# A change to a kernel

A Trainium2 kernel in Tile. Each change is traced through the code before it is run; then its result is given, and at the end why.

## The kernel

This version passes the check below.

~~~python
from contextlib import ExitStack
import concourse.bass as bass
import concourse.tile as tile
from concourse import mybir
from concourse.bass import ts
from concourse.masks import make_identity
from concourse._compat import with_exitstack
F32 = mybir.dt.float32
FR = mybir.dt.float32r
BF = mybir.dt.bfloat16
I32 = mybir.dt.int32
AF = mybir.ActivationFunctionType
ALU = mybir.AluOpType
AX = mybir.AxisListType
PSUM = bass.MemoryType.PSUM
TB = 384
@with_exitstack
def xattn_moe_kernel(
    ctx: ExitStack,
    tc: tile.TileContext,
    x: bass.AP,
    context: bass.AP,
    w_q: bass.AP,
    w_k: bass.AP,
    w_v: bass.AP,
    w_o: bass.AP,
    b_o: bass.AP,
    gate: bass.AP,
    W1: bass.AP,
    b1: bass.AP,
    W2: bass.AP,
    b2: bass.AP,
    out: bass.AP,
):
    nc = tc.nc
    P = 128
    B, S, D = x.shape
    C = context.shape[2]
    INNER = w_q.shape[1]
    DH = 64
    E, _, H = W1.shape
    G = 4
    NG = B // G
    T = G * S
    ND = D // P
    CB = C - P
    NI = INNER // P
    NH = H // P
    SCALE = DH ** -0.5
    EPS = 1e-5
    NTOK = B * S
    REG = NTOK + TB
    NB = (2 * NTOK + E * (TB - 1)) // TB
    NBA = 6
    NT = TB // P
    RW = D + E + 1
    TOK = D + E
    keep = ctx.enter_context(tc.tile_pool(name="keep", bufs=1))
    slots = nc.dram_tensor("slots", (E * REG + TB, RW), F32, kind="Internal").ap()
    ident = keep.tile([P, P], F32, name="ident")
    make_identity(nc, ident)
    b1T = keep.tile([P, NH, E], F32, name="b1T")
    free = keep.tile([P, E], F32, name="free")
    for e in range(E):
        nc.gpsimd.memset(free[:, e : e + 1], float(e * REG))
    empty = keep.tile([P, NT, RW], F32, name="empty")
    nc.gpsimd.memset(empty, 0.0)
    emptyi = keep.tile([P, NT], I32, name="emptyi")
    nc.gpsimd.iota(emptyi, pattern=[[1, NT]], base=NTOK, channel_multiplier=NT)
    nc.vector.tensor_copy(empty[:, :, TOK], emptyi)
    nc.sync.dma_start(out=slots[E * REG :].rearrange("(p i) d -> p i d", i=NT), in_=empty)
    nc.sync.dma_start(
        out=out[NTOK:].rearrange("(p i) d -> p i d", i=NT), in_=empty[:, :, 0:D]
    )
    small = ctx.enter_context(tc.tile_pool(name="small", bufs=2))
    rows = ctx.enter_context(tc.tile_pool(name="rows", bufs=1))
    order = keep.tile([P, G, E], F32, name="order")
    for e in range(E):
        nc.gpsimd.memset(order[:, :, e : e + 1], float(E - e))
    ones = keep.tile([P, P], BF, name="ones")
    nc.vector.memset(ones, 1.0)
    tri = keep.tile([P, P], BF, name="tri")
    nc.gpsimd.affine_select(
        out=tri, in_=ones, pattern=[[1, P]], compare_op=ALU.is_gt, fill=0.0, base=0, channel_multiplier=-1
    )
    toki = keep.tile([P, NG * G], I32, name="toki")
    nc.gpsimd.iota(toki, pattern=[[P, NG * G]], base=0, channel_multiplier=1)
    tok = keep.tile([P, NG * G], F32, name="tok")
    nc.vector.tensor_copy(tok, toki)
    half = keep.tile([P, G], F32, name="half")
    nc.gpsimd.memset(half, -0.5)
    wg = keep.tile([P, ND, E], F32, name="wg")
    nc.sync.dma_start(out=wg, in_=gate.rearrange("(c p) e -> p c e", p=P))
    def layernorm(xs, dst, name):
        mv = small.tile([P, G, 2], F32, tag="mv", name=f"mv_{name}")
        for t in range(G):
            st = small.tile([P, 6], F32, tag="st", name=f"st_{name}_{t}")
            nc.vector.bn_stats(st, xs[:, t, :])
            nc.vector.bn_aggr(mv[:, t, :], st)
        rs = small.tile([P, G], F32, tag="rs", name=f"rs_{name}")
        nc.vector.tensor_scalar(rs, mv[:, :, 1], EPS, None, ALU.add)
        nc.gpsimd.tensor_tensor(rs, rs, half, ALU.pow)
        for t in range(G):
            nc.vector.tensor_scalar(
                dst[:, t, 0:D], xs[:, t, :], mv[:, t, 0:1], rs[:, t : t + 1], ALU.subtract, ALU.mult
            )
    def flat(p):
        return p.rearrange("p t s -> p (t s)")
    def best(g, n, score):
        m = small.tile([P, G], F32, tag="m", name=f"m{n}_{g}")
        nc.vector.tensor_reduce(m, score, AX.X, ALU.max)
        key = small.tile([P, G, E], F32, tag="key", name=f"key{n}_{g}")
        nc.vector.tensor_tensor(key, score, m.unsqueeze(2).to_broadcast([P, G, E]), ALU.is_equal)
        nc.vector.tensor_tensor(key, key, order, ALU.mult)
        km = small.tile([P, G], F32, tag="km", name=f"km{n}_{g}")
        nc.vector.tensor_reduce(km, key, AX.X, ALU.max)
        hot = small.tile([P, G, E], F32, tag=f"hot{n}", name=f"hot{n}_{g}")
        nc.vector.tensor_tensor(hot, key, km.unsqueeze(2).to_broadcast([P, G, E]), ALU.is_equal)
        return hot
    def dispatch(g, xs, ps_tr, ps_o):
        row = rows.tile([P, G, RW], F32, tag="row", name=f"row_{g}")
        layernorm(xs, row, f"f{g}")
        nc.scalar.dma_start(
            out=out[g * T : (g + 1) * T].rearrange("(t p) d -> p t d", p=P), in_=xs
        )
        yield
        nT = rows.tile([P, ND, T], F32, tag="nT", name=f"nT_{g}")
        for c in range(ND):
            pt = ps_tr[0].tile([P, G, P], F32, tag=ps_tr[1], name=f"np_{g}_{c}")
            for t in range(G):
                nc.tensor.transpose(pt[:, t, :], row[:, t, ts(c, P)], ident)
            nc.scalar.copy(nT[:, c], flat(pt))
        yield
        pg = ps_o[0].tile([P, G, E], F32, tag=ps_o[1], name=f"pg_{g}")
        for t in range(G):
            for c in range(ND):
                nc.tensor.matmul(
                    pg[:, t, :], nT[:, c, ts(t, P)], wg[:, c, :], start=(c == 0), stop=(c == ND - 1)
                )
        yield
        m = small.tile([P, G], F32, tag="gm", name=f"gm_{g}")
        nc.vector.tensor_reduce(m, pg, AX.X, ALU.max)
        raw = small.tile([P, G, E], F32, tag="praw", name=f"praw_{g}")
        nc.vector.tensor_tensor(raw, pg, m.unsqueeze(2).to_broadcast([P, G, E]), ALU.subtract)
        nc.scalar.activation(raw, raw, AF.Exp)
        s = small.tile([P, G], F32, tag="gs", name=f"gs_{g}")
        nc.vector.tensor_reduce(s, raw, AX.X, ALU.add)
        nc.vector.reciprocal(s, s)
        nc.vector.tensor_tensor(raw, raw, s.unsqueeze(2).to_broadcast([P, G, E]), ALU.mult)
        hot1 = best(g, 1, raw)
        rest = small.tile([P, G, E], F32, tag="rest", name=f"rest_{g}")
        nc.vector.scalar_tensor_tensor(rest, hot1, -2.0, raw, ALU.mult, ALU.add)
        hot2 = best(g, 2, rest)
        both = small.tile([P, G + 1, E], BF, tag="both", name=f"both_{g}")
        nc.gpsimd.memset(both[:, G], 0.0)
        nc.vector.tensor_tensor(both[:, 0:G], hot1, hot2, ALU.add)
        yield
        pr = ps_o[0].tile([P, G + 1, E], F32, tag=ps_o[1], name=f"pr_{g}")
        nc.tensor.matmul(pr, tri, both, start=True, stop=False)
        for t in range(1, G + 1):
            last = t == G
            nc.tensor.matmul(pr[:, t:, :], ones, both[:, : G + 1 - t, :], start=False, stop=last)
        slot = small.tile([P, G, E], F32, tag="slot", name=f"slot_{g}")
        nc.vector.tensor_tensor(
            slot, pr[:, 0:G, :], free.unsqueeze(1).to_broadcast([P, G, E]), ALU.add
        )
        nc.vector.tensor_tensor(free, pr[:, G, :], free, ALU.add)
        nc.vector.tensor_tensor(raw, raw, both[:, 0:G], ALU.mult)
        nc.vector.tensor_reduce(s, raw, AX.X, ALU.add)
        nc.vector.tensor_scalar(s, s, 1e-12, None, ALU.max)
        nc.vector.reciprocal(s, s)
        nc.vector.tensor_tensor(
            row[:, :, D : D + E], raw, s.unsqueeze(2).to_broadcast([P, G, E]), ALU.mult
        )
        nc.vector.tensor_copy(row[:, :, TOK], tok[:, ts(g, G)])
        yield
        sel = small.tile([P, 2, G], F32, tag="sel", name=f"sel_{g}")
        for n, hot in ((0, hot1), (1, hot2)):
            nc.vector.tensor_tensor(hot, hot, slot, ALU.mult)
            nc.vector.tensor_reduce(sel[:, n, :], hot, AX.X, ALU.add)
        idx = small.tile([P, 2, G], I32, tag="idx", name=f"idx_{g}")
        nc.vector.tensor_copy(idx, sel)
        for t in range(G):
            for n in range(2):
                d = nc.gpsimd.indirect_dma_start(
                    out=slots,
                    out_offset=bass.IndirectOffsetOnAxis(ap=idx[:, n, t : t + 1], axis=0),
                    in_=row[:, t, :],
                    in_offset=None,
                )
                tc.add_to_no_dep_group("dispatch", d.ins)
                tc.declare_no_dep(d.ins, group="dispatch", reason="each token and choice has its own slot")
    with ExitStack() as ctx1:
        const = ctx1.enter_context(tc.tile_pool(name="const", bufs=1))
        xpool = ctx1.enter_context(tc.tile_pool(name="xpool", bufs=2))
        one = ctx1.enter_context(tc.tile_pool(name="one", bufs=1))
        two = ctx1.enter_context(tc.tile_pool(name="two", bufs=2))
        ps_mm = ctx1.enter_context(tc.tile_pool(name="ps_mm", bufs=4, space=PSUM))
        ps_sc = ctx1.enter_context(tc.tile_pool(name="ps_sc", bufs=1, space=PSUM))
        ps_tr = ctx1.enter_context(tc.tile_pool(name="ps_tr", bufs=2, space=PSUM))
        def load_x(g):
            xs = xpool.tile([P, G, D], F32, tag="x", name=f"x_{g}")
            nc.sync.dma_start(out=xs, in_=x[g * G : (g + 1) * G].rearrange("b p d -> p b d"))
            return xs
        def load_context(g):
            cs = xpool.tile([P, G, 2 * P], F32, tag="ctx", name=f"ctx_{g}", bufs=1)
            src = context[g * G : (g + 1) * G].rearrange("b p d -> p b d")
            nc.sync.dma_start(out=cs[:, :, 0:C], in_=src)
            nc.sync.dma_start(out=cs[:, :, C : C + CB], in_=src[:, :, P:C])
            return cs
        xin, cin = {0: load_x(0)}, {0: load_context(0)}
        def halves(dst_hi, dst_lo, src, scale=1.0):
            nc.scalar.mul(dst_hi, src, scale)
            nc.vector.scalar_tensor_tensor(dst_lo, src, scale, dst_hi.bitcast(F32), ALU.mult, ALU.subtract)
        wq_hi = const.tile([P, ND, INNER], FR, name="wq_hi")
        wq_lo = const.tile([P, ND, INNER], FR, name="wq_lo")
        for c in range(ND):
            raw = two.tile([P, INNER], F32, tag="at", bufs=3, name=f"wq_{c}")
            nc.sync.dma_start(out=raw, in_=w_q[ts(c, P)])
            halves(wq_hi[:, c], wq_lo[:, c], raw, SCALE)
        wkv = []
        for n, w in (("k", w_k), ("v", w_v)):
            a_hi = const.tile([P, INNER], FR, name=f"w{n}a_hi")
            a_lo = const.tile([P, INNER], FR, name=f"w{n}a_lo")
            b_hi = const.tile([P, INNER], FR, name=f"w{n}b_hi")
            b_lo = const.tile([CB, INNER], FR, name=f"w{n}b_lo")
            raw = two.tile([P, INNER], F32, tag="at", bufs=3, name=f"w{n}_a")
            nc.scalar.dma_start(out=raw, in_=w[0:P])
            halves(a_hi, a_lo, raw)
            raw = two.tile([P, INNER], F32, tag="at", bufs=3, name=f"w{n}_b")
            nc.scalar.dma_start(out=raw[0:CB], in_=w[P:C])
            nc.scalar.dma_start(out=raw[CB : 2 * CB], in_=w[P:C])
            nc.scalar.copy(b_hi, raw)
            nc.vector.tensor_tensor(b_lo, raw[0:CB], b_hi.bitcast(F32)[0:CB], ALU.subtract)
            wkv.append((a_hi, a_lo, b_hi, b_lo))
        wk, wv = wkv
        wo_hi = const.tile([P, NI, D], FR, name="wo_hi")
        wo_lo = const.tile([P, NI, D], FR, name="wo_lo")
        wov = w_o.rearrange("(c p) n -> p c n", p=P)
        for c in range(2):
            raw = two.tile([P, NI // 2, D], F32, tag="at", bufs=3, name=f"wo_{c}")
            nc.sync.dma_start(out=raw, in_=wov[:, ts(c, NI // 2)])
            halves(wo_hi[:, ts(c, NI // 2)], wo_lo[:, ts(c, NI // 2)], raw)
        bo = const.tile([P, D], F32, name="bo")
        nc.sync.dma_start(out=bo, in_=b_o.partition_broadcast(P))
        b1r = const.tile([E * NH, P], F32, name="b1r")
        nc.sync.dma_start(out=b1r, in_=b1.rearrange("e (c p) -> (e c) p", p=P))
        b1p = ps_mm.tile([P, E, NH], F32, tag="mm", name="b1p")
        nc.tensor.transpose(b1p.rearrange("p e n -> p (e n)"), b1r, ident[: E * NH, : E * NH])
        nc.vector.tensor_copy(b1T, b1p.rearrange("p e n -> p n e"))
        def context_side(g):
            cs = cin.pop(g)
            pt = ps_tr.tile([P, G, P], F32, tag="tr", name=f"cap_{g}")
            for t in range(G):
                nc.tensor.transpose(pt[:, t, :], cs[:, t, 0:P], ident)
            a_hi = two.tile([P, T], FR, tag="ca_hi", name=f"ca_hi_{g}")
            nc.scalar.copy(a_hi, flat(pt))
            a_lo = two.tile([P, T], FR, tag="ca_lo", name=f"ca_lo_{g}")
            nc.vector.tensor_tensor(a_lo, flat(pt), a_hi.bitcast(F32), ALU.subtract)
            pt = ps_tr.tile([P, G, P], F32, tag="tr", name=f"cbp_{g}")
            for t in range(G):
                nc.tensor.transpose(pt[:, t, :], cs[:, t, P : 2 * P], ident)
            b = two.tile([P, T], FR, tag="cb", name=f"cb_{g}")
            nc.scalar.copy(b, flat(pt))
            nc.vector.tensor_tensor(b[CB:P], flat(pt)[CB:P], b.bitcast(F32)[CB:P], ALU.subtract)
            return a_hi, a_lo, b
        def normalised(g):
            xs = xin[g]
            xn = one.tile([P, G, D], F32, tag="xn", name=f"xn_{g}")
            layernorm(xs, xn, f"a{g}")
            nc.gpsimd.tensor_tensor(xs, xs, bo.unsqueeze(1).to_broadcast([P, G, D]), ALU.add)
            return xn
        def query_side(g, xn):
            hi = two.tile([P, ND, T], FR, tag="x_hi", name=f"x_hi_{g}")
            lo = two.tile([P, ND, T], FR, tag="x_lo", name=f"x_lo_{g}")
            def parts():
                for c in range(ND):
                    pt = ps_tr.tile([P, G, P], F32, tag="tr", name=f"xp_{g}_{c}")
                    for t in range(G):
                        nc.tensor.transpose(pt[:, t, :], xn[:, t, ts(c, P)], ident)
                    nc.scalar.copy(hi[:, c], flat(pt))
                    nc.vector.tensor_tensor(lo[:, c], flat(pt), hi[:, c].bitcast(F32), ALU.subtract)
                    yield
            return (hi, lo), parts()
        def context_terms(c, w, cols_c, cols_w):
            a_hi, a_lo, b = c
            wa_hi, wa_lo, wb_hi, wb_lo = w
            return [
                (a_hi[:, cols_c], wa_hi[:, cols_w]),
                (a_lo[:, cols_c], wa_hi[:, cols_w]),
                (a_hi[:, cols_c], wa_lo[:, cols_w]),
                (b[:, cols_c], wb_hi[:, cols_w]),
                (b[0:CB, cols_c], wb_lo[:, cols_w]),
            ]
        def values(g, n, t, c):
            u = n * G + t
            v = one.tile([P, 512], F32, tag=f"v{n}{t}", name=f"v_{g}_{n}_{t}")
            pv = ps_mm.tile([P, 512], F32, tag="mm", name=f"pv_{g}_{u}")
            terms = context_terms(c, wv, ts(t, P), ts(n, 512))
            for k, (a, w) in enumerate(terms):
                nc.tensor.matmul(pv, a, w, start=(k == 0), stop=(k == len(terms) - 1))
            if t % 2 == 0:
                nc.vector.tensor_copy(v, pv)
            else:
                nc.scalar.copy(v, pv)
            vs[n, t] = v
        def projections(g, i, xT, c):
            hi, lo = xT
            pq = ps_mm.tile([P, T], F32, tag="mm", name=f"pq_{g}_{i}")
            terms = []
            for k in range(ND):
                terms += [
                    (wq_hi[:, k, ts(i, P)], hi[:, k]),
                    (wq_hi[:, k, ts(i, P)], lo[:, k]),
                    (wq_lo[:, k, ts(i, P)], hi[:, k]),
                ]
            for k, (w, a) in enumerate(terms):
                nc.tensor.matmul(pq, w, a, start=(k == 0), stop=(k == len(terms) - 1))
            qT = two.tile([P, T], F32, tag="qT", name=f"qT_{g}_{i}")
            nc.vector.tensor_copy(qT, pq)
            pk = ps_mm.tile([P, T], F32, tag="mm", name=f"pk_{g}_{i}")
            terms = context_terms(c, wk, slice(0, T), ts(i, P))
            for k, (a, w) in enumerate(terms):
                nc.tensor.matmul(pk, w, a, start=(k == 0), stop=(k == len(terms) - 1))
            kT = two.tile([P, T], F32, tag="kT", name=f"kT_{g}_{i}")
            nc.vector.tensor_copy(kT, pk)
            return qT, kT
        def scores(g, i, qT, kT):
            sc = ps_sc.tile([P, 2, G, S], F32, tag="sc", name=f"sc_{g}_{i}")
            for h in range(2):
                for t in range(G):
                    nc.tensor.matmul(
                        sc[:, h, t, :], qT[ts(h, DH), ts(t, P)], kT[ts(h, DH), ts(t, P)], start=True, stop=True
                    )
            scf = sc.rearrange("p h t k -> p (h t) k")
            mx = small.tile([P, 2 * G], F32, tag="mx", name=f"mx_{g}_{i}")
            nc.vector.tensor_reduce(mx, scf, AX.X, ALU.max, negate=True)
            at = two.tile([P, 2 * G, S], F32, tag="at", bufs=3, name=f"at_{g}_{i}")
            for k in range(2 * G):
                nc.scalar.activation(at[:, k, :], scf[:, k, :], AF.Exp, bias=mx[:, k : k + 1])
            sm = small.tile([P, 2 * G], F32, tag="sm", name=f"sm_{g}_{i}")
            nc.vector.tensor_reduce(sm, at, AX.X, ALU.add)
            rc = small.tile([P, 2 * G], F32, tag="rc", name=f"rc_{g}_{i}")
            nc.vector.reciprocal(rc, sm)
            nc.gpsimd.tensor_tensor(at, at, rc.unsqueeze(2).to_broadcast([P, 2 * G, S]), ALU.mult)
            return at
        def turn(g, i, at):
            aT = []
            for h in range(2):
                pt = ps_tr.tile([P, G, S], F32, tag="tr", name=f"atp_{g}_{i}_{h}")
                for t in range(G):
                    nc.tensor.transpose(pt[:, t, :], at[:, h * G + t, :], ident)
                a = two.tile([P, G, S], F32, tag="aT", name=f"aT_{g}_{i}_{h}")
                nc.scalar.copy(a, pt)
                aT.append(a)
            return aT
        def mix(g, i, aT):
            col = i * P % 512
            po = ps_mm.tile([P, T], F32, tag="mm", name=f"av_{g}_{i}")
            for t in range(G):
                for h in range(2):
                    nc.tensor.matmul(
                        po[ts(h, DH), ts(t, P)],
                        vs[i * P // 512, t][:, col + h * DH : col + (h + 1) * DH],
                        aT[h][:, t, :],
                        start=True,
                        stop=True,
                    )
            hi = one.tile([P, T], FR, tag=f"o_hi{i}", name=f"o_hi_{g}_{i}")
            nc.scalar.copy(hi, po)
            lo = one.tile([P, T], FR, tag=f"o_lo{i}", name=f"o_lo_{g}_{i}")
            nc.vector.tensor_tensor(lo, po, hi.bitcast(F32), ALU.subtract)
            return hi, lo
        def project(g, oT, xs):
            for t in range(G):
                po = ps_mm.tile([P, D], F32, tag="mm", name=f"po_{g}_{t}")
                for i in range(NI):
                    hi, lo = oT[i]
                    terms = [(hi, wo_hi), (hi, wo_lo), (lo, wo_hi)]
                    for k, (a, w) in enumerate(terms):
                        nc.tensor.matmul(
                            po, a[:, ts(t, P)], w[:, i], start=(i + k == 0), stop=(i == NI - 1 and k == 2)
                        )
                nc.vector.tensor_tensor(xs[:, t, :], po, xs[:, t, :], ALU.add)
        NJ = NG * NI
        cT, xT, vs, qk, at = {}, {}, {}, {}, {}
        cT[0] = context_side(0)
        xT[0], parts = query_side(0, normalised(0))
        for _ in parts:
            pass
        for i in range(3):
            qk[i] = projections(0, i, xT[0], cT[0])
            if i < 2:
                at[i] = scores(0, i, *qk.pop(i))
        for t in range(G):
            values(0, 0, t, cT[0])
        oT = []
        routing = None
        for j in range(NJ):
            g, i = divmod(j, NI)
            more = g + 1 < NG
            aT = turn(g, i, at.pop(j))
            if j + 2 < NJ:
                at[j + 2] = scores(*divmod(j + 2, NI), *qk.pop(j + 2))
            if j + 3 < NJ:
                g2, i2 = divmod(j + 3, NI)
                qk[j + 3] = projections(g2, i2, xT[g2], cT[g2])
            if i == 3 and more:
                xT[g + 1], parts = query_side(g + 1, xn)
                next(parts)
            if i < G:
                values(g, 1, i, cT[g])
            elif more:
                values(g + 1, 0, i - G, cT[g + 1])
            oT.append(mix(g, i, aT))
            if i == 3 and more:
                next(parts)
            if more:
                if i == 0:
                    cin[g + 1] = load_context(g + 1)
                    xin[g + 1] = load_x(g + 1)
                elif i == 1:
                    xn = normalised(g + 1)
                elif i == 2:
                    cT[g + 1] = context_side(g + 1)
            if routing is not None:
                next(routing, None)
            if i == NI - 1:
                xs = xin.pop(g)
                project(g, oT, xs)
                routing = dispatch(g, xs, (ps_tr, "tr"), (ps_mm, "mm")) if g + 1 < NG else None
                oT = []
    NK = -(-NTOK // TB)
    meta = ctx.enter_context(tc.tile_pool(name="meta", bufs=1))
    def numbered(pattern, base, name):
        i = meta.tile([P] + [n for _, n in pattern], I32, name=f"{name}i")
        nc.gpsimd.iota(i, pattern=pattern, base=base, channel_multiplier=0)
        f = meta.tile([P] + [n for _, n in pattern], F32, name=name)
        nc.vector.tensor_copy(f, i)
        return f
    def schedule(n, count, begin, name):
        cum = meta.tile([P, E + 1], F32, name=f"cum{name}")
        nc.vector.memset(cum[:, 0:1], 0.0)
        nc.vector.tensor_copy(cum[:, 1:], count)
        for e in range(1, E):
            nc.vector.tensor_tensor(cum[:, e + 1 : e + 2], cum[:, e + 1 : e + 2], cum[:, e : e + 1], ALU.add)
        blk = numbered([[1, n], [0, E + 1]], 0, f"blk{name}")
        ge = meta.tile([P, n, E + 1], F32, name=f"ge{name}")
        nc.vector.tensor_tensor(ge, blk, cum.unsqueeze(1).to_broadcast([P, n, E + 1]), ALU.is_ge)
        hot = meta.tile([P, n, E], F32, name=f"hot{name}")
        nc.vector.tensor_tensor(hot, ge[:, :, 0:E], ge[:, :, 1:], ALU.subtract)
        shift = meta.tile([P, E], F32, name=f"shift{name}")
        nc.vector.scalar_tensor_tensor(shift, cum[:, 0:E], -float(TB), begin, ALU.mult, ALU.add)
        first = meta.tile([P, n, E], F32, name=f"first{name}")
        nc.vector.scalar_tensor_tensor(
            first, blk[:, :, 0:E], float(TB), shift.unsqueeze(1).to_broadcast([P, n, E]), ALU.mult, ALU.add
        )
        nc.vector.tensor_tensor(first, first, hot, ALU.mult)
        nos = meta.tile([P, 2, n], F32, name=f"nos{name}")
        nc.vector.tensor_reduce(nos[:, 0, :], first, AX.X, ALU.add)
        nc.vector.scalar_tensor_tensor(
            nos[:, 0, :], ge[:, :, E], float(E * REG), nos[:, 0, :], ALU.mult, ALU.add
        )
        nc.vector.tensor_reduce(nos[:, 1, :], ge[:, :, 1:E], AX.X, ALU.add)
        nosi = meta.tile([P, 2, n], I32, name=f"nosi{name}")
        nc.vector.tensor_copy(nosi, nos)
        return hot, nosi
    def multiples(base, op, name):
        lim = numbered([[REG, E], [TB, NK]], base, f"lim{name}")
        nc.vector.tensor_tensor(lim, lim, free.unsqueeze(2).to_broadcast([P, E, NK]), op)
        count = meta.tile([P, E], F32, name=f"count{name}")
        nc.vector.tensor_reduce(count, lim, AX.X, ALU.add)
        return count
    with ExitStack() as ctx2:
        wpool = ctx2.enter_context(tc.tile_pool(name="wpool", bufs=2))
        bpool = ctx2.enter_context(tc.tile_pool(name="bpool", bufs=2))
        hp = ctx2.enter_context(tc.tile_pool(name="hp", bufs=2))
        ps_h = ctx2.enter_context(tc.tile_pool(name="ps_h", bufs=3, space=PSUM))
        ps_x = ctx2.enter_context(tc.tile_pool(name="ps_x", bufs=2, space=PSUM))
        ps_y = ctx2.enter_context(tc.tile_pool(name="ps_y", bufs=3, space=PSUM))
        start = numbered([[REG, E]], 0, "start")
        hotA, nosiA = schedule(NBA, multiples(TB, ALU.is_le, "A"), start, "A")
        planB = {}
        def rest():
            freei = meta.tile([P, E], I32, name="freei")
            nc.vector.tensor_copy(freei, free)
            for e in range(E):
                r = nc.sync.value_load(freei[0:1, e : e + 1], min_val=e * REG, max_val=e * REG + NTOK)
                d = nc.sync.dma_start(
                    out=slots[bass.ds(r, TB), :].rearrange("(p i) d -> p i d", i=NT), in_=empty
                )
                tc.add_to_no_dep_group("fill", d.ins)
                tc.declare_no_dep(d.ins, group="fill", reason="each expert has its own region")
            done = meta.tile([P, E], F32, name="done")
            nc.vector.tensor_reduce(done, hotA.rearrange("p n e -> p e n"), AX.X, ALU.add)
            count = multiples(0, ALU.is_lt, "B")
            nc.vector.tensor_tensor(count, count, done, ALU.subtract)
            begin = meta.tile([P, E], F32, name="begin")
            nc.vector.scalar_tensor_tensor(begin, done, float(TB), start, ALU.mult, ALU.add)
            planB["hot"], planB["nosi"] = schedule(NB - NBA, count, begin, "B")
        def of(b, what):
            if b < NBA:
                return (hotA if what == "hot" else nosiA), b
            return planB[what], b - NBA
        behind = []
        def numbers(b):
            nosi, k = of(b, "nosi")
            r = nc.sync.value_load(nosi[0:1, 0, k : k + 1], min_val=0, max_val=E * REG)
            e = nc.sync.value_load(nosi[0:1, 1, k : k + 1], min_val=0, max_val=E - 1)
            return r, e
        def fetch(b):
            with tc.issue_after(behind[-1]) if behind else ExitStack():
                r, e = numbers(b)
            xb = bpool.tile([P, NT, RW], F32, tag="xb", name=f"xb_{b}", bufs=3)
            nc.sync.dma_start(out=xb, in_=slots[bass.ds(r, TB), :].rearrange("(p i) d -> p i d", i=NT))
            w1 = wpool.tile([P, ND, H], F32, tag="w1", name=f"w1_{b}")
            nc.sync.dma_start(
                out=w1,
                in_=W1[bass.ds(e, 1)].rearrange("o (c p) h -> p (o c) h", p=P),
            )
            w2 = wpool.tile([P, NH, D], F32, tag="w2", name=f"w2_{b}")
            nc.sync.dma_start(
                out=w2,
                in_=W2[bass.ds(e, 1)].rearrange("o (c p) d -> p (o c) d", p=P),
            )
            bb = wpool.tile([P, D], F32, tag="bb", name=f"bb_{b}", bufs=3)
            d = nc.sync.dma_start(out=bb, in_=b2[bass.ds(e, 1)].rearrange("o d -> (o d)").partition_broadcast(P))
            behind.append(d.ins)
            return xb, w1, w2, bb
        def split(hi, lo, src):
            nc.scalar.copy(hi, src)
            nc.vector.tensor_tensor(lo, src, hi.bitcast(F32), ALU.subtract)
        def prepare_first(b, xb, w1):
            x_hi = bpool.tile([P, ND, TB], FR, tag="x_hi", name=f"bx_hi_{b}")
            x_lo = bpool.tile([P, ND, TB], FR, tag="x_lo", name=f"bx_lo_{b}")
            w_hi = wpool.tile([P, ND, H], FR, tag="w1_hi", name=f"w1_hi_{b}")
            w_lo = wpool.tile([P, ND, H], FR, tag="w1_lo", name=f"w1_lo_{b}")
            bias = bpool.tile([P, NH], F32, tag="bias", name=f"bias_{b}")
            def parts():
                for c in range(ND):
                    pt = ps_x.tile([P, TB], F32, tag="x", name=f"bxp_{b}_{c}")
                    for t in range(NT):
                        nc.tensor.transpose(pt[:, ts(t, P)], xb[:, t, ts(c, P)], ident)
                    split(x_hi[:, c], x_lo[:, c], pt)
                    split(w_hi[:, c], w_lo[:, c], w1[:, c])
                    if c == 0:
                        hot, k = of(b, "hot")
                        bs = bpool.tile([P, NH, E], F32, tag="bs", name=f"bs_{b}")
                        nc.vector.tensor_tensor(
                            bs, b1T, hot[:, k].unsqueeze(1).to_broadcast([P, NH, E]), ALU.mult
                        )
                        nc.vector.tensor_reduce(bias, bs, AX.X, ALU.add)
                    yield
            return (x_hi, x_lo, w_hi, w_lo, bias), parts()
        def prepare_second(b, xb, w2):
            w_hi = wpool.tile([P, NH, D], FR, tag="w2_hi", name=f"w2_hi_{b}")
            w_lo = wpool.tile([P, NH, D], FR, tag="w2_lo", name=f"w2_lo_{b}")
            gt = bpool.tile([P, NT], F32, tag="gt", name=f"gt_{b}")
            tk = bpool.tile([P, NT], I32, tag="tk", name=f"tk_{b}")
            def parts():
                for c in range(ND):
                    half = ts(c, NH // ND)
                    split(w_hi[:, half], w_lo[:, half], w2[:, half])
                    if c == 0:
                        hot, k = of(b, "hot")
                        gs = bpool.tile([P, NT, E], F32, tag="gs", name=f"gs_{b}")
                        nc.vector.tensor_tensor(
                            gs, xb[:, :, D : D + E], hot[:, k].unsqueeze(1).to_broadcast([P, NT, E]), ALU.mult
                        )
                        nc.vector.tensor_reduce(gt, gs, AX.X, ALU.add)
                        nc.vector.tensor_copy(tk, xb[:, :, TOK])
                    yield
            return (w_hi, w_lo, gt, tk), parts()
        def first_layer(b, n, x_hi, x_lo, w_hi, w_lo, bias):
            ph = ps_h.tile([P, TB], F32, tag="h", name=f"ph_{b}_{n}")
            for c in range(ND):
                terms = [(w_hi, x_hi), (w_hi, x_lo), (w_lo, x_hi)]
                for k, (w, a) in enumerate(terms):
                    nc.tensor.matmul(
                        ph, w[:, c, ts(n, P)], a[:, c], start=(c + k == 0), stop=(c == ND - 1 and k == 2)
                    )
            h = hp.tile([P, TB], F32, tag="h", name=f"h_{b}_{n}")
            nc.scalar.activation(h, ph, AF.Relu, bias=bias[:, n : n + 1])
            h_hi = hp.tile([P, TB], FR, tag=f"h_hi{n}", name=f"h_hi_{b}_{n}")
            nc.vector.tensor_copy(h_hi, h)
            h_lo = hp.tile([P, TB], FR, tag=f"h_lo{n}", name=f"h_lo_{b}_{n}")
            eng = nc.gpsimd if n % 2 == 0 else nc.vector
            eng.tensor_tensor(h_lo, h, h_hi.bitcast(F32), ALU.subtract)
            return h_hi, h_lo
        def second_layer(b, t, hs, bb, w_hi, w_lo, gt, tk):
            y = bpool.tile([P, D], F32, tag=f"y{t}", name=f"y_{b}_{t}")
            py = ps_y.tile([P, D], F32, tag="y", name=f"py_{b}_{t}")
            for n in range(NH):
                h_hi, h_lo = hs[n]
                terms = [(h_hi, w_hi), (h_hi, w_lo), (h_lo, w_hi)]
                for k, (a, w) in enumerate(terms):
                    nc.tensor.matmul(
                        py, a[:, ts(t, P)], w[:, n], start=(n + k == 0), stop=(n == NH - 1 and k == 2)
                    )
            nc.vector.tensor_tensor(y, py, bb, ALU.add)
            nc.gpsimd.tensor_tensor(y, y, gt[:, t : t + 1].to_broadcast([P, D]), ALU.mult)
            d = nc.gpsimd.indirect_dma_start(
                out=out,
                out_offset=bass.IndirectOffsetOnAxis(ap=tk[:, t : t + 1], axis=0),
                in_=y,
                in_offset=None,
                compute_op=ALU.add,
            )
            tc.add_to_no_dep_group(f"combine{b}", d.ins)
            tc.declare_no_dep(d.ins, group=f"combine{b}", reason="an expert has a token once")
        routing = dispatch(NG - 1, xs, (ps_x, "x"), (ps_y, "y"))
        next(routing)
        got = {b: fetch(b) for b in range(2)}
        first, parts = prepare_first(0, *got[0][:2])
        for _ in parts:
            pass
        pend = None
        for b in range(NB):
            xb, w1, w2, bb = got.pop(b)
            if b + 2 < NB:
                got[b + 2] = fetch(b + 2)
            second, parts2 = prepare_second(b, xb, w2)
            if b + 1 < NB:
                following, parts = prepare_first(b + 1, *got[b + 1][:2])
            hs = []
            for n in range(NH):
                hs.append(first_layer(b, n, *first))
                next(parts if n < ND else parts2, None)
                if pend is not None and n > 0:
                    second_layer(pend[0], n - 1, *pend[1:])
                if b < NBA:
                    next(routing, None)
                    if b == NBA - 3 and n == 0:
                        rest()
            pend = (b, hs, bb) + second
            first = following
        for t in range(NT):
            second_layer(pend[0], t, *pend[1:])
_INS = [
    "x", "ctx_768", "L0_xattn_w_q", "L0_xattn_w_k", "L0_xattn_w_v", "L0_xattn_w_o", "L0_xattn_b_o",
    "L0_ffn_gate", "L0_ffn_W1", "L0_ffn_b1", "L0_ffn_W2", "L0_ffn_b2",
]
def kernel(**inputs):
    import numpy as _np
    import concourse.bacc as _bacc
    import concourse.tile as _tile
    from concourse import mybir as _mybir
    from concourse.bass_utils import run_bass_kernel_spmd as _run
    nc = _bacc.Bacc("TRN2", target_bir_lowering=False, num_devices=1)
    arrays, args = {}, []
    for name in _INS:
        a = _np.ascontiguousarray(inputs[name])
        arrays[f"in_{name}_dram"] = a
        args.append(nc.dram_tensor(f"in_{name}_dram", a.shape, _mybir.dt.from_np(a.dtype), kind="ExternalInput").ap())
    b, s, d = inputs["x"].shape
    args.append(nc.dram_tensor("out_dram", (b * s + TB, d), _mybir.dt.float32, kind="ExternalOutput").ap())
    with _tile.TileContext(nc) as tc:
        xattn_moe_kernel(tc, *args)
    r = _run(nc, [arrays], core_ids=[0])
    return r.results[0]["out_dram"][: b * s].reshape(b, s, d)
~~~

## The check

Each version is built for the chip and then run in the instruction-level simulator with its race detector on. The run must end, and the outputs must be finite and agree with the reference within bounds. A version can fail by a data race, a semaphore race, a deadlock, NaN or inf, wrong values, a read of memory that it has not written, or a refusal by the build. The simulator fills memory that was never written with NaN and refuses most reads of bytes that still belong to an earlier tile. Tile gives a tile its slot at its first write; tiles of one tag take their slots in the order in which the code first writes them, while other ready work may be reordered; a deadlock over slots is found when the kernel is built.

## Change 1, to the kernel above

~~~diff
--- before.py
+++ after.py
@@ -65,13 +65,12 @@
         nc.gpsimd.memset(free[:, e : e + 1], float(e * REG))
     empty = keep.tile([P, NT, RW], F32, name="empty")
     nc.gpsimd.memset(empty, 0.0)
-    emptyi = keep.tile([P, NT], I32, name="emptyi")
-    nc.gpsimd.iota(emptyi, pattern=[[1, NT]], base=NTOK, channel_multiplier=NT)
-    nc.vector.tensor_copy(empty[:, :, TOK], emptyi)
-    nc.sync.dma_start(out=slots[E * REG :].rearrange("(p i) d -> p i d", i=NT), in_=empty)
-    nc.sync.dma_start(
-        out=out[NTOK:].rearrange("(p i) d -> p i d", i=NT), in_=empty[:, :, 0:D]
-    )
+    def empties():
+        emptyi = keep.tile([P, NT], I32, name="emptyi")
+        nc.gpsimd.iota(emptyi, pattern=[[1, NT]], base=NTOK, channel_multiplier=NT)
+        nc.vector.tensor_copy(empty[:, :, TOK], emptyi)
+        nc.sync.dma_start(out=slots[E * REG :].rearrange("(p i) d -> p i d", i=NT), in_=empty)
+        nc.sync.dma_start(out=out[NTOK:].rearrange("(p i) d -> p i d", i=NT), in_=empty[:, :, 0:D])
     small = ctx.enter_context(tc.tile_pool(name="small", bufs=2))
     rows = ctx.enter_context(tc.tile_pool(name="rows", bufs=1))
     order = keep.tile([P, G, E], F32, name="order")
@@ -90,7 +89,6 @@
     half = keep.tile([P, G], F32, name="half")
     nc.gpsimd.memset(half, -0.5)
     wg = keep.tile([P, ND, E], F32, name="wg")
-    nc.sync.dma_start(out=wg, in_=gate.rearrange("(c p) e -> p c e", p=P))
     def layernorm(xs, dst, name):
         mv = small.tile([P, G, 2], F32, tag="mv", name=f"mv_{name}")
         for t in range(G):
@@ -208,46 +206,54 @@
             nc.sync.dma_start(out=cs[:, :, 0:C], in_=src)
             nc.sync.dma_start(out=cs[:, :, C : C + CB], in_=src[:, :, P:C])
             return cs
-        xin, cin = {0: load_x(0)}, {0: load_context(0)}
         def halves(dst_hi, dst_lo, src, scale=1.0):
             nc.scalar.mul(dst_hi, src, scale)
             nc.vector.scalar_tensor_tensor(dst_lo, src, scale, dst_hi.bitcast(F32), ALU.mult, ALU.subtract)
-        wq_hi = const.tile([P, ND, INNER], FR, name="wq_hi")
-        wq_lo = const.tile([P, ND, INNER], FR, name="wq_lo")
-        for c in range(ND):
-            raw = two.tile([P, INNER], F32, tag="at", bufs=3, name=f"wq_{c}")
-            nc.sync.dma_start(out=raw, in_=w_q[ts(c, P)])
-            halves(wq_hi[:, c], wq_lo[:, c], raw, SCALE)
-        wkv = []
-        for n, w in (("k", w_k), ("v", w_v)):
+        def query_weights():
+            hi = const.tile([P, ND, INNER], FR, name="wq_hi")
+            lo = const.tile([P, ND, INNER], FR, name="wq_lo")
+            for c in range(ND):
+                raw = two.tile([P, INNER], F32, tag="at", bufs=3, name=f"wq_{c}")
+                nc.sync.dma_start(out=raw, in_=w_q[ts(c, P)])
+                halves(hi[:, c], lo[:, c], raw, SCALE)
+            return hi, lo
+        def context_weights(n, w):
             a_hi = const.tile([P, INNER], FR, name=f"w{n}a_hi")
             a_lo = const.tile([P, INNER], FR, name=f"w{n}a_lo")
             b_hi = const.tile([P, INNER], FR, name=f"w{n}b_hi")
             b_lo = const.tile([CB, INNER], FR, name=f"w{n}b_lo")
             raw = two.tile([P, INNER], F32, tag="at", bufs=3, name=f"w{n}_a")
-            nc.scalar.dma_start(out=raw, in_=w[0:P])
+            nc.sync.dma_start(out=raw, in_=w[0:P])
             halves(a_hi, a_lo, raw)
             raw = two.tile([P, INNER], F32, tag="at", bufs=3, name=f"w{n}_b")
-            nc.scalar.dma_start(out=raw[0:CB], in_=w[P:C])
-            nc.scalar.dma_start(out=raw[CB : 2 * CB], in_=w[P:C])
+            nc.sync.dma_start(out=raw[0:CB], in_=w[P:C])
+            nc.sync.dma_start(out=raw[CB : 2 * CB], in_=w[P:C])
             nc.scalar.copy(b_hi, raw)
             nc.vector.tensor_tensor(b_lo, raw[0:CB], b_hi.bitcast(F32)[0:CB], ALU.subtract)
-            wkv.append((a_hi, a_lo, b_hi, b_lo))
-        wk, wv = wkv
-        wo_hi = const.tile([P, NI, D], FR, name="wo_hi")
-        wo_lo = const.tile([P, NI, D], FR, name="wo_lo")
-        wov = w_o.rearrange("(c p) n -> p c n", p=P)
-        for c in range(2):
-            raw = two.tile([P, NI // 2, D], F32, tag="at", bufs=3, name=f"wo_{c}")
-            nc.sync.dma_start(out=raw, in_=wov[:, ts(c, NI // 2)])
-            halves(wo_hi[:, ts(c, NI // 2)], wo_lo[:, ts(c, NI // 2)], raw)
-        bo = const.tile([P, D], F32, name="bo")
-        nc.sync.dma_start(out=bo, in_=b_o.partition_broadcast(P))
-        b1r = const.tile([E * NH, P], F32, name="b1r")
-        nc.sync.dma_start(out=b1r, in_=b1.rearrange("e (c p) -> (e c) p", p=P))
-        b1p = ps_mm.tile([P, E, NH], F32, tag="mm", name="b1p")
-        nc.tensor.transpose(b1p.rearrange("p e n -> p (e n)"), b1r, ident[: E * NH, : E * NH])
-        nc.vector.tensor_copy(b1T, b1p.rearrange("p e n -> p n e"))
+            return a_hi, a_lo, b_hi, b_lo
+        def output_weights():
+            hi = const.tile([P, NI, D], FR, name="wo_hi")
+            lo = const.tile([P, NI, D], FR, name="wo_lo")
+            wov = w_o.rearrange("(c p) n -> p c n", p=P)
+            for c in range(2):
+                raw = two.tile([P, NI // 2, D], F32, tag="at", bufs=3, name=f"wo_{c}")
+                nc.sync.dma_start(out=raw, in_=wov[:, ts(c, NI // 2)])
+                halves(hi[:, ts(c, NI // 2)], lo[:, ts(c, NI // 2)], raw)
+            return hi, lo
+        def first_bias():
+            b1r = const.tile([E * NH, P], F32, name="b1r")
+            nc.sync.dma_start(out=b1r, in_=b1.rearrange("e (c p) -> (e c) p", p=P))
+            b1p = ps_mm.tile([P, E, NH], F32, tag="mm", name="b1p")
+            nc.tensor.transpose(b1p.rearrange("p e n -> p (e n)"), b1r, ident[: E * NH, : E * NH])
+            nc.vector.tensor_copy(b1T, b1p.rearrange("p e n -> p n e"))
+        keys = []
+        for n in range(2):
+            pair = []
+            for s_ in ("hi", "lo"):
+                k = const.tile([P, G, 2, S], FR, name=f"k_{s_}{n}")
+                nc.vector.memset(k.bitcast(F32), 0.0)
+                pair.append(k)
+            keys.append(pair)
         def context_side(g):
             cs = cin.pop(g)
             pt = ps_tr.tile([P, G, P], F32, tag="tr", name=f"cap_{g}")
@@ -271,8 +277,8 @@
             nc.gpsimd.tensor_tensor(xs, xs, bo.unsqueeze(1).to_broadcast([P, G, D]), ALU.add)
             return xn
         def query_side(g, xn):
-            hi = two.tile([P, ND, T], FR, tag="x_hi", name=f"x_hi_{g}")
-            lo = two.tile([P, ND, T], FR, tag="x_lo", name=f"x_lo_{g}")
+            hi = two.tile([P, ND, T], FR, tag="x_hi", bufs=1, name=f"x_hi_{g}")
+            lo = two.tile([P, ND, T], FR, tag="x_lo", bufs=1, name=f"x_lo_{g}")
             def parts():
                 for c in range(ND):
                     pt = ps_tr.tile([P, G, P], F32, tag="tr", name=f"xp_{g}_{c}")
@@ -316,23 +322,34 @@
                 ]
             for k, (w, a) in enumerate(terms):
                 nc.tensor.matmul(pq, w, a, start=(k == 0), stop=(k == len(terms) - 1))
-            qT = two.tile([P, T], F32, tag="qT", name=f"qT_{g}_{i}")
-            nc.vector.tensor_copy(qT, pq)
+            q_hi = two.tile([P, T], FR, tag="q_hi", name=f"q_hi_{g}_{i}")
+            nc.scalar.copy(q_hi, pq)
+            q_lo = two.tile([P, T], FR, tag="q_lo", name=f"q_lo_{g}_{i}")
+            nc.vector.tensor_tensor(q_lo, pq, q_hi.bitcast(F32), ALU.subtract)
             pk = ps_mm.tile([P, T], F32, tag="mm", name=f"pk_{g}_{i}")
             terms = context_terms(c, wk, slice(0, T), ts(i, P))
             for k, (a, w) in enumerate(terms):
                 nc.tensor.matmul(pk, w, a, start=(k == 0), stop=(k == len(terms) - 1))
-            kT = two.tile([P, T], F32, tag="kT", name=f"kT_{g}_{i}")
-            nc.vector.tensor_copy(kT, pk)
-            return qT, kT
-        def scores(g, i, qT, kT):
-            sc = ps_sc.tile([P, 2, G, S], F32, tag="sc", name=f"sc_{g}_{i}")
+            k_hi, k_lo = keys[i % 2]
+            pkt = pk.rearrange("p (t k) -> p t k", k=S)
             for h in range(2):
-                for t in range(G):
+                r = ts(h, DH)
+                nc.scalar.copy(k_hi[r, :, h, :], pkt[r])
+                nc.vector.tensor_tensor(k_lo[r, :, h, :], pkt[r], k_hi.bitcast(F32)[r, :, h, :], ALU.subtract)
+            return q_hi, q_lo, k_hi, k_lo
+        def scores(g, i, q_hi, q_lo, k_hi, k_lo):
+            sc = ps_sc.tile([P, G, 2, S], F32, tag="sc", name=f"sc_{g}_{i}")
+            for t in range(G):
+                terms = [(q_hi, k_hi), (q_hi, k_lo), (q_lo, k_hi)]
+                for n, (q, k) in enumerate(terms):
                     nc.tensor.matmul(
-                        sc[:, h, t, :], qT[ts(h, DH), ts(t, P)], kT[ts(h, DH), ts(t, P)], start=True, stop=True
+                        sc[:, t].rearrange("p h k -> p (h k)"),
+                        q[:, ts(t, P)],
+                        k[:, t].rearrange("p h k -> p (h k)"),
+                        start=(n == 0),
+                        stop=(n == 2),
                     )
-            scf = sc.rearrange("p h t k -> p (h t) k")
+            scf = sc.rearrange("p t h k -> p (t h) k")
             mx = small.tile([P, 2 * G], F32, tag="mx", name=f"mx_{g}_{i}")
             nc.vector.tensor_reduce(mx, scf, AX.X, ALU.max, negate=True)
             at = two.tile([P, 2 * G, S], F32, tag="at", bufs=3, name=f"at_{g}_{i}")
@@ -349,7 +366,7 @@
             for h in range(2):
                 pt = ps_tr.tile([P, G, S], F32, tag="tr", name=f"atp_{g}_{i}_{h}")
                 for t in range(G):
-                    nc.tensor.transpose(pt[:, t, :], at[:, h * G + t, :], ident)
+                    nc.tensor.transpose(pt[:, t, :], at[:, 2 * t + h, :], ident)
                 a = two.tile([P, G, S], F32, tag="aT", name=f"aT_{g}_{i}_{h}")
                 nc.scalar.copy(a, pt)
                 aT.append(a)
@@ -384,16 +401,29 @@
                 nc.vector.tensor_tensor(xs[:, t, :], po, xs[:, t, :], ALU.add)
         NJ = NG * NI
         cT, xT, vs, qk, at = {}, {}, {}, {}, {}
-        cT[0] = context_side(0)
-        xT[0], parts = query_side(0, normalised(0))
+        xin, cin = {0: load_x(0)}, {}
+        bo = const.tile([P, D], F32, name="bo")
+        xn = normalised(0)
+        wq_hi, wq_lo = query_weights()
+        cin[0] = load_context(0)
+        xT[0], parts = query_side(0, xn)
         for _ in parts:
             pass
-        for i in range(3):
+        wk = context_weights("k", w_k)
+        cT[0] = context_side(0)
+        for i in range(2):
             qk[i] = projections(0, i, xT[0], cT[0])
-            if i < 2:
-                at[i] = scores(0, i, *qk.pop(i))
+        nc.sync.dma_start(out=bo, in_=b_o.partition_broadcast(P))
+        wv = context_weights("v", w_v)
+        for i in range(2):
+            at[i] = scores(0, i, *qk.pop(i))
+        qk[2] = projections(0, 2, xT[0], cT[0])
         for t in range(G):
             values(0, 0, t, cT[0])
+        wo_hi, wo_lo = output_weights()
+        first_bias()
+        nc.sync.dma_start(out=wg, in_=gate.rearrange("(c p) e -> p c e", p=P))
+        empties()
         oT = []
         routing = None
         for j in range(NJ):
@@ -405,7 +435,7 @@
             if j + 3 < NJ:
                 g2, i2 = divmod(j + 3, NI)
                 qk[j + 3] = projections(g2, i2, xT[g2], cT[g2])
-            if i == 3 and more:
+            if i == 4 and more:
                 xT[g + 1], parts = query_side(g + 1, xn)
                 next(parts)
             if i < G:
@@ -413,7 +443,7 @@
             elif more:
                 values(g + 1, 0, i - G, cT[g + 1])
             oT.append(mix(g, i, aT))
-            if i == 3 and more:
+            if i == 4 and more:
                 next(parts)
             if more:
                 if i == 0:
~~~

### Trace

1. The diff, hunk by hunk.
- Hunk 1: `emptyi`, the copy into `empty[:, :, TOK]` and the two DMAs to `slots[E * REG :]` and `out[NTOK:]` move into `empties()`.
- Hunk 2: the DMA into `wg` leaves the top.
- Hunk 3: the weight loads become functions (tag `at`, bufs=3; k and v loads move from the scalar queue to the sync queue). The `bo` tile and its DMA leave. Four new `const` tiles `keys`, [P, G, 2, S] FR, are zeroed.
- Hunk 4: tags `x_hi`, `x_lo` get bufs=1.
- Hunk 5: `qT`, `kT` are replaced by `q_hi`, `q_lo` (pool `two`) and `keys[i % 2]`. `sc` becomes [P, G, 2, S], with three accumulated matmuls per t.
- Hunk 6: `turn` reads `at[:, 2 * t + h, :]`.
- Hunk 7: the prologue is reordered: `bo` tile, `normalised(0)`, weights, projections, the `bo` DMA, then `wg` and `empties()`.
- Hunks 8 and 9: `query_side(g + 1, xn)` moves from i == 3 to i == 4.

2. Constants. The loop calls `next(parts)` twice per group, so ND = 2 and D = 256. `raw[CB : 2 * CB]` fills a [P, INNER] tile that is copied whole, so CB = 64. `values` uses halves n = 0, 1 of 512 columns, so INNER = 1024 and NI = 8. S = 128, G = 4, T = 512.

3. `empties()` and `wg`. Who reads them first? `wg` is read in `dispatch`, whose first generator is made at i == 7 of group 0, after the prologue's DMA. `empty[:, :, TOK]` is read by the two DMAs inside `empties()` and by `rest()` in the second phase. The slot tail is read by `fetch`, and `out[NTOK:]` is added to by `second_layer`, both later in the code. `b1T`, `wo_hi`, `wk` and `wv` are each written before `prepare_first`, `project`, `projections` and `values` use them. All of these have their writer first.

4. `bo`. The new prologue, in code order:
`bo = const.tile([P, D], F32, name="bo")`
`xn = normalised(0)`
and, after two projections, `nc.sync.dma_start(out=bo, in_=b_o.partition_broadcast(P))`.
`normalised` ends with `nc.gpsimd.tensor_tensor(xs, xs, bo.unsqueeze(1).to_broadcast([P, G, D]), ALU.add)`.
Does anything write `bo` between the `tile()` call and this add? Between the two lines there is only `layernorm(xs, xn, "a0")`, which writes `mv`, `st`, `rs` and `xn`. The DMA is the only writer of `bo` in the whole kernel, and it now stands after the read. In the passing version the DMA came before `normalised(0)`; that read-after-write edge is gone. What Tile sees from the code order is a read and then a write, so the DMA is placed behind the add, not in front of it. The add for g = 0 therefore reads 128 partitions × 1024 bytes of `bo` that the kernel has not written, on every schedule. The tile has no first write at that point, so it has no slot of its own either. The calls `normalised(g + 1)` for g + 1 ≥ 1, at i == 1 of the loop, come after the DMA and are sound.

5. Following that read. The result goes in place into `xin[0]`. `xn` was formed before the add, so the attention is untouched. At j = 7 `project(0, oT, xs)` adds onto `xs`, and `dispatch` normalises it and stores it to `out[0:512]`. If the read were let through, NaN would reach 512 output rows and the gate values of group 0. That is downstream. The first event is the read of an unwritten tile. How the builder treats such a read is not printed, and the verdict does not lean on it.

6. `keys`. `nc.vector.memset(k.bitcast(F32), 0.0)` covers all four tiles. `projections` writes `k_hi[0:64, :, 0, :]` and `k_hi[64:128, :, 1, :]`, and the same for `k_lo`. The other blocks stay zero. In `scores`, column (h, k) of `k[:, t]` is nonzero only on partitions ts(h, 64), so the 128-row contraction with `q[:, ts(t, P)]` gives head h's score. Both inputs and the output of the subtract start on partition 0 or 64 together, and only `pkt` is in PSUM. Is a pair overwritten before it is read? Prologue: projections 0 and 1 write pairs 0 and 1, scores 0 and 1 read them, projection 2 writes pair 0. At j = 0 scores(2) reads pair 0, then projections(3) writes pair 1. At j = 5 scores(0, 7) reads pair 1, then projections(1, 0) writes pair 0, last read by scores(0, 6) at j = 4. NI is even, so parity of i follows j. At j = NJ − 3 scores reads the pair written at j = NJ − 4. Each read sits between its write and the next.

7. PSUM in `scores`. `sc` is 4 × 2 × 128 × 4 = 4096 bytes, two banks as before: t = 0, 1 in the first, t = 2, 3 in the second. Each output is 256 columns inside one bank. The Trainium skill, "PSUM — Partial Sum Buffer", states that a first matmul clears the written-bits of the whole bank but not the data, and that matmuls start and complete in program order. Group t = 0 issues its three matmuls before t = 1 starts, and nothing accumulates on t = 0 afterwards, so its sum survives. Banks total 4 + 2 + 2 = 8. All matmuls use 128 rows, so no two row tiles meet in a bank.

8. Layout. `scf` is indexed (t h), so entry 2t + h; `turn` reads `at[:, 2 * t + h, :]`, which matches. `mx`, `sm` and `rc` follow the same index.

9. One buffer for `x_hi`, `x_lo`. At j = 8g + 4 projections(g, 7) is the last reader of `xT[g]` and stands before `query_side(g + 1, xn)`. Its `pq` slot does not depend on the new transposes. Both parts are issued within i == 4, and projections(g + 1, 0) comes at i == 5. The slot is released by work already issued ahead, so no cycle forms.

10. Tags `q_hi`, `q_lo` and `at`. With bufs=2, projections 0 and 1 take both q slots, and projection 2 follows scores 0. The `at` tag has three slots: `at[0]` and `at[1]` hold two until `turn`. `wo_0` and `wo_1` take the third in turn, each freed by `halves`, which needs nothing from the loop. At j = 0 `at[2]` takes it after them.

11. SBUF per partition. `keys` adds 4 × 4096 = 16 KiB. `q_hi`, `q_lo` (2 × 2 × 2 KiB) replace `qT`, `kT` of equal size. `x_hi`, `x_lo` drop from 16 KiB to 8 KiB. Net growth is 8 KiB. E, H and B are not printed, so the total cannot be formed.

12. Weighing. Steps 3 and 6 to 10 close on printed lines. Step 11 leaves a space refusal unshown. Step 4 is certain on every schedule and comes at the very start: the GpSimd add in `normalised(0)` reads `bo` ahead of its only DMA. The forecast is a failure by a read of unwritten memory, with NaN in group 0 as the later consequence.

Verdict before the run: it reads memory that it has not written, or goes out of bounds (chance of passing: 3 in 100).

### Result

The version read memory that it had not written, or went out of bounds.

~~~text
RuntimeError: Attempt to read data for sbuf tensor bo_132 (id: 22) accessed memory that's uninitialized
~~~

## Trying a fix

Step 4 found this fault. The message's `bo_132 (id: 22)` is the `bo` tile, read by the GpSimd add in `normalised(0)` ahead of its only DMA. A repair must put that DMA before the call; moving this one line leaves the rest of the new prologue order intact.

~~~diff
--- before.py
+++ after.py
@@ -404,4 +404,5 @@
         xin, cin = {0: load_x(0)}, {}
         bo = const.tile([P, D], F32, name="bo")
+        nc.sync.dma_start(out=bo, in_=b_o.partition_broadcast(P))
         xn = normalised(0)
         wq_hi, wq_lo = query_weights()
@@ -414,5 +415,4 @@
         for i in range(2):
             qk[i] = projections(0, i, xT[0], cT[0])
-        nc.sync.dma_start(out=bo, in_=b_o.partition_broadcast(P))
         wv = context_weights("v", w_v)
         for i in range(2):
~~~

The DMA now fills all 128 partitions of `bo` before the first add, and Tile sees a write followed by a read. No tile or byte is added; `x` is still loaded first. The other late writers, for `wg`, `b1T` and `empty`, precede their readers. The remaining risk is a fault later in the run that the early stop hid, such as one in the zero-padded `keys` scores. The slot orders and two-bank `sc` layout check out, so passing is likely. Chance of passing: 88 in 100.

The patched version passed the check.

The run confirms that the one moved line suffices in the simulator, with the rest of the change in place; the patched version was not run on a chip. The patch cures the fault. It gives up the late place of the `bo` DMA, which now stands ahead of the `w_q` loads; in the kernel before the change it stood behind them. The other place to mend was the add inside `normalised`, whose group 0 result is first needed by `project`: moving that add behind the DMA would also put the write first, so the words "A repair must put that DMA before the call" were too strict.

## Why change 1 failed

The rule that decides the case is that dependencies follow the order in which the code writes the accesses: a read placed before its writer gets no wait on it. The message, and the pass after the one line moved, bear it out. Before the change, the DMA into `bo` stood ahead of `normalised(0)`, so the add waited for it.

A chip would be harmed too (not run): the add would take whatever those SBUF bytes hold.

The trace in hindsight. Step 4 decided it. Step 3 holds one false statement: `empty[:, :, TOK]` is read by only one of the two DMAs inside `empties()`, the one to `slots[E * REG :]`, because the DMA to `out[NTOK:]` reads `empty[:, :, 0:D]` and TOK = D + E lies outside that range. Its conclusion, that the writer comes first, stands. In step 7, "All matmuls use 128 rows" holds for `scores` but not for the whole kernel: the last term of `context_terms`, `b[0:CB, cols_c]` with `wb_lo`, has 64 rows, and the change did not touch it.

Step 2 inferred ND = 2 and NI = 8 from the loops, since the shapes are not printed; the byte counts of `bo` in step 4 and of `x_hi`, `x_lo` in step 11 rest on ND = 2, while those of step 7 rest on G = 4 and S = 128. Two doubts are settled. Step 5 left open how the builder treats a read before the first write: the build accepted it and the simulator refused it. Step 11 left space open: the version was built, so SBUF sufficed. The patched version keeps the lines closed in steps 3 and 6 to 10.

To carry over. When a change reorders a prologue and moves a load later, list every helper called before the load's new place and check inside each for a read of that tile; a `tile()` call writes nothing, so a write of the tile must stand in the code between that call and the first read of it.
